# A change to a kernel

A Trainium2 kernel in Tile for eight cores. Each change is traced through the code before it is run; then its result is given, and at the end why.

## The inputs

From the reference program:

~~~python
kernel_name = 'mk_flamingo_gated_d1_seqx_r8_426a03'
~~~

The reference program's inputs, by name, type and shape, before any split over the cores:

~~~text
x: bfloat16 [8, 128, 128]
ctx_1024: bfloat16 [8, 128, 128]
fside_Bx1xSxS2_0: bfloat16 [8, 1, 128, 128]
g_xattn: bfloat16 [1]
g_ffn: bfloat16 [1]
L0_xattn_Wq: bfloat16 [1024, 128]
L0_xattn_Wk: bfloat16 [1024, 128]
L0_xattn_Wv: bfloat16 [1024, 128]
L0_xattn_Wo: bfloat16 [128, 1024]
L0_ffn_shared_gate: bfloat16 [256, 128]
L0_ffn_shared_up: bfloat16 [256, 128]
L0_ffn_shared_down: bfloat16 [128, 256]
L0_ffn_gate_w: bfloat16 [8, 128, 256]
L0_ffn_up_w: bfloat16 [8, 128, 256]
L0_ffn_down_w: bfloat16 [8, 256, 128]
L0_ffn_router_w: bfloat16 [8, 128]
L0_ffn_routing_bias: bfloat16 [8]
~~~

## The kernel

This version passes the check below.

~~~python
import numpy as np
import concourse.bass as bass
import concourse.tile as tile
from concourse import mybir
F32 = mybir.dt.float32
F16 = mybir.dt.float16
BF = mybir.dt.bfloat16
U32 = mybir.dt.uint32
ACTF = mybir.ActivationFunctionType
ALU = mybir.AluOpType
AX = mybir.AxisListType
ET = mybir.EngineType
_ALL = ("core_a", "core_b", "hbm")
def input_shard_spec():
    return {
        "x": (_ALL, None, None),
        "ctx_1024": (_ALL, None, None),
        "fside_Bx1xSxS2_0": (_ALL, None, None, None),
    }
def kernel(tc, ins, outs):
    nc = tc.nc
    out = outs[0]
    P = 128
    with (
        nc.allow_low_precision(reason="hi/lo split operands"),
        tc.tile_pool(name="c", bufs=1) as cp,
        tc.tile_pool(name="ps", bufs=1, space=bass.MemoryType.PSUM) as pb,
        tc.manual_schedule(engines={ET.PE, ET.DVE, ET.Activation, ET.Pool, ET.SP}),
    ):
        def bank(i, shape, dt=F32, name="b"):
            return pb.tile(shape, dt, name=name, tag=f"b{i}")
        def c(shape, dt, name):
            return cp.tile(shape, dt, name=name, tag=name)
        mm = nc.tensor.matmul
        tr = nc.tensor.transpose
        x_bf = c([P, P], BF, "x_bf")
        ctx_bf = c([P, P], BF, "ctx_bf")
        mask_bf = c([P, P], BF, "mask_bf")
        nc.sync.dma_start(x_bf[:], ins["x"][0])
        nc.scalar.dma_start(ctx_bf[:], ins["ctx_1024"][0])
        wkT = c([P, 1, 1024], BF, "wkT")
        wqT = c([P, 1, 1024], BF, "wqT")
        wvT = c([P, 1, 1024], BF, "wvT")
        woT = c([P, 8, P], BF, "woT")
        nc.sync.dma_start_transpose(wkT[:], ins["L0_xattn_Wk"][:, :])
        nc.sync.dma_start_transpose(wqT[:], ins["L0_xattn_Wq"][:, :])
        nc.sync.dma_start_transpose(wvT[:], ins["L0_xattn_Wv"][:, :])
        nc.sync.dma_start_transpose(woT[:], ins["L0_xattn_Wo"][:, :])
        sgT = c([P, 1, 256], BF, "sgT")
        suT = c([P, 1, 256], BF, "suT")
        sdT = c([P, 2, P], BF, "sdT")
        gw = c([P, 8, 256], BF, "gw")
        uw = c([P, 8, 256], BF, "uw")
        dw = c([P, 8, 2, P], BF, "dw")
        nc.sync.dma_start(gw[:], ins["L0_ffn_gate_w"].rearrange("e h i -> h e i"))
        nc.sync.dma_start_transpose(sgT[:], ins["L0_ffn_shared_gate"][:, :])
        nc.sync.dma_start_transpose(suT[:], ins["L0_ffn_shared_up"][:, :])
        nc.sync.dma_start_transpose(sdT[:], ins["L0_ffn_shared_down"][:, :])
        nc.sync.dma_start(uw[:], ins["L0_ffn_up_w"].rearrange("e h i -> h e i"))
        nc.sync.dma_start(dw[:], ins["L0_ffn_down_w"].rearrange("e (i t) h -> i e t h", t=2))
        rw = c([8, P], BF, "rw")
        gg = c([P, 2], BF, "gg")
        rb = c([P, 8], BF, "rb")
        nc.gpsimd.dma_start(mask_bf[:], ins["fside_Bx1xSxS2_0"][0, 0])
        ones = c([P, P], F32, "ones")
        nc.gpsimd.memset(ones[:], 1.0)
        id32 = c([P, P], F32, "id32")
        nc.gpsimd.affine_select(out=id32[:], in_=ones[:], pattern=[[-1, P]], base=0,
                                channel_multiplier=1, compare_op=ALU.is_equal, fill=0.0)
        idb = c([P, P], BF, "idb")
        nc.gpsimd.tensor_copy(idb[:], id32[:])
        nidb = c([P, P], BF, "nidb")
        nc.gpsimd.tensor_scalar(out=nidb[:], in0=id32[:], scalar1=-1.0, scalar2=None, op0=ALU.mult)
        epst = c([P, 1], F32, "epst")
        nc.gpsimd.memset(epst[:], 1e-5)
        nc.gpsimd.dma_start(rw[:], ins["L0_ffn_router_w"][:, :])
        nc.gpsimd.dma_start(gg[:, 0:1], ins["g_xattn"][:].unsqueeze(0).to_broadcast([P, 1]))
        nc.gpsimd.dma_start(gg[:, 1:2], ins["g_ffn"][:].unsqueeze(0).to_broadcast([P, 1]))
        nc.gpsimd.dma_start(rb[:], ins["L0_ffn_routing_bias"][:].unsqueeze(0).to_broadcast([P, 8]))
        id16 = c([P, P], F16, "id16")
        nc.gpsimd.tensor_copy(id16[:], id32[:])
        one16 = c([P, 1], F16, "one16")
        nc.gpsimd.memset(one16[:], 1.0)
        iota = c([P, 8], F32, "iota")
        for e in range(8):
            nc.gpsimd.memset(iota[:, e:e + 1], float(e))
        cm = c([P, 8], F32, "cm")
        nc.gpsimd.memset(cm[:], float(np.exp(-1.0)))
        wm = c([P, 512], BF, "wm")
        nc.vector.memset(wm[:], 0.0)
        nc.scalar.preload_act_table_set("natural_log_exp_and_others")
        wps = bank(1, [P, 512], name="warm")
        def warm(n, cols=512):
            for _ in range(n):
                mm(wps[:, 0:cols], wm[:, 0:P], wm[:, 0:cols], start=True, stop=True)
        warm(5)
        st1 = c([P, 6], F32, "st1")
        nc.vector.bn_stats(st1[:], x_bf[:])
        mv1 = c([P, 2], F32, "mv1")
        nc.vector.bn_aggr(mv1[:], st1[:])
        lv1 = c([P, 1], F32, "lv1")
        nc.scalar.activation(lv1[:], mv1[:, 1:2], ACTF.Ln, bias=epst[:])
        rs1 = c([P, 1], F32, "rs1")
        nc.scalar.activation(rs1[:], lv1[:], ACTF.Exp, scale=-0.5)
        S = [None] * 4
        def masks(b):
            S[b] = bank(2 + b, [P, 4, P], name="S")
            mm(S[b][:], nidb[:], mask_bf[:].unsqueeze(1).to_broadcast([P, 4, P]),
               start=True, stop=False, skip_group_check=True)
        ctp = bank(6, [P, P], BF, "ctp")
        tr(ctp[:], ctx_bf[:], idb[:])
        ctxT = c([P, P], BF, "ctxT")
        nc.vector.tensor_copy(ctxT[:], ctp[:])
        xn = c([P, P], F32, "xn")
        nc.vector.tensor_scalar(out=xn[:], in0=x_bf[:], scalar1=mv1[:, 0:1], scalar2=rs1[:],
                                op0=ALU.subtract, op1=ALU.mult)
        masks(0)
        masks(1)
        Kf = c([P, 8, P], F32, "Kf")
        Qf = c([P, 8, P], F32, "Qf")
        VT = c([P, 8, P], F16, "VT")
        xtp = bank(7, [P, P], F32, "xtp")
        tr(xtp[:], xn[:], id32[:])
        def proj(b, w, half, rhs):
            ps = bank(b, [P, 4, P], name="pj")
            for i in range(4):
                cc = half * 4 + i
                for j, r in enumerate(rhs):
                    mm(ps[:, i, :], w[:, 0, cc * P:(cc + 1) * P], r, start=(j == 0), stop=(j == len(rhs) - 1))
            return ps
        xh = c([P, P], F16, "xh")
        xl = c([P, P], F16, "xl")
        nc.scalar.copy(xh[:], xtp[:])
        nc.vector.tensor_tensor(out=xl[:], in0=xtp[:], in1=xh[:], op=ALU.subtract)
        kp0 = proj(0, wkT, 0, [ctxT[:]])
        nc.scalar.copy(Kf[:, 0:4, :], kp0[:])
        rst = c([8, 6], F32, "rst")
        nc.vector.bn_stats(rst[:], rw[:])
        rmv = c([8, 2], F32, "rmv")
        nc.vector.bn_aggr(rmv[:], rst[:])
        rwc = c([8, P], F32, "rwc")
        nc.vector.tensor_scalar(out=rwc[:], in0=rw[:], scalar1=rmv[:, 0:1], scalar2=None, op0=ALU.subtract)
        masks(2)
        qp0 = proj(6, wqT, 0, [xh[:], xl[:]])
        nc.scalar.activation(Qf[:, 0:4, :], qp0[:], ACTF.Copy, scale=-1.0)
        kp1 = proj(1, wkT, 1, [ctxT[:]])
        nc.vector.tensor_copy(Kf[:, 4:8, :], kp1[:])
        qp1 = proj(7, wqT, 1, [xh[:], xl[:]])
        nc.scalar.activation(Qf[:, 4:8, :], qp1[:], ACTF.Copy, scale=-1.0)
        def qk(p, lo, hi):
            for i in range(lo, hi):
                for par in range(2):
                    r = slice(64 * par, 64 * par + 64)
                    cc = 4 * p + i
                    mm(S[2 * p + par][:, i, :], Qf[r, cc, :], Kf[r, cc, :],
                       start=False, stop=False, skip_group_check=True)
        mn = c([P, 4, 4], BF, "mn")
        def rowmin(b):
            nc.vector.tensor_reduce(out=mn[:, b, :], in_=S[b][:], axis=AX.X, op=ALU.min)
        def submin(b):
            mm(S[b][:], nidb[:], mn[:, b, :].unsqueeze(2).to_broadcast([P, 4, P]),
               start=False, stop=True, skip_group_check=True)
        E = [c([P, 4, P], F16, f"E{b}") for b in range(4)]
        def expo(b):
            nc.scalar.activation(E[b][:], S[b][:], ACTF.Exp, scale=-1.0)
        VW = [c([P, 4, P], F16, f"VW{b}") for b in range(4)]
        vps = {}
        def vwo(p, bk):
            for par in range(2):
                vps[2 * p + par] = bank(bk + par, [P, 4, P], name="vw")
            for i in range(4):
                for par in range(2):
                    r = slice(64 * par, 64 * par + 64)
                    mm(vps[2 * p + par][:, i, :], VT[r, 4 * p + i, :], woT[r, 4 * p + i, :], start=True, stop=True)
        vt0 = proj(0, wvT, 0, [ctxT[:]])
        nc.scalar.copy(VT[:, 0:4, :], vt0[:])
        rwt = bank(6, [P, 8], name="rwt")
        tr(rwt[:], rwc[:], id32[0:8, 0:8])
        rwT = c([P, 8], F32, "rwT")
        nc.vector.tensor_copy(rwT[:], rwt[:])
        e2 = c([P, 2], F32, "e2")
        nc.scalar.activation(e2[:], gg[:], ACTF.Exp, scale=2.0)
        nc.gpsimd.tensor_scalar(out=e2[:], in0=e2[:], scalar1=1.0, scalar2=None, op0=ALU.add)
        tg = c([P, 2], F32, "tg")
        qk(0, 0, 4)
        masks(3)
        qk(1, 0, 4)
        rowmin(0)
        rowmin(1)
        submin(0)
        expo(0)
        vt1 = proj(1, wvT, 1, [ctxT[:]])
        rowmin(2)
        submin(1)
        expo(1)
        nc.scalar.copy(VT[:, 4:8, :], vt1[:])
        vwo(0, 6)
        rowmin(3)
        ETs = [c([P, 4, P], F16, f"ET{b}") for b in range(4)]
        def etrans(b):
            t = bank(2 + b, [P, 4, P], F16, name="etp")
            for i in range(4):
                tr(t[:, i, :], E[b][:, i, :], id16[:])
            return t[:]
        sbank = [6, 6, 0, 1]
        stile = {}
        def pv(b):
            Y = bank(2 + b, [P, 4, P], name="Y")
            if sbank[b] not in stile:
                stile[sbank[b]] = bank(sbank[b], [P, 16], name="ssum")
            ss = stile[sbank[b]]
            for i in range(4):
                mm(ss[:, 4 * b + i:4 * b + i + 1], ETs[b][:, i, :], one16[:], start=True, stop=True)
                mm(Y[:, i, :], ETs[b][:, i, :], VW[b][:, i, :], start=True, stop=True)
            r = c([P, 4], F32, f"r{b}")
            nc.vector.reciprocal(r[:], ss[:, 4 * b:4 * b + 4])
            Ys = c([P, 4, P], F16, f"Ys{b}")
            nc.vector.tensor_tensor(out=Ys[:], in0=Y[:], in1=r[:].unsqueeze(2).to_broadcast([P, 4, P]), op=ALU.mult)
            return Ys
        def yacc(b, Ys):
            for i in range(4):
                mm(y[:], id16[:], Ys[:, i, :], start=(b == 0 and i == 0), stop=(b == 3 and i == 3))
        mine = c([P, P], BF, "mine")
        every = c([P, 8, P], BF, "every")
        with tc.collective(replica_groups=[list(range(8))], shared_outs=[every[:]], sems=1) as col:
            t0 = etrans(0)
            submin(2)
            nc.vector.tensor_copy(ETs[0][:], t0)
            expo(2)
            t1 = etrans(1)
            vwo(1, 0)
            submin(3)
            nc.scalar.copy(VW[0][:], vps[0][:])
            nc.vector.tensor_copy(VW[1][:], vps[1][:])
            nc.vector.tensor_copy(ETs[1][:], t1)
            expo(3)
            y = bank(7, [P, P], name="y")
            Ys0 = pv(0)
            t2 = etrans(2)
            nc.scalar.copy(VW[2][:], vps[2][:])
            Ys1 = pv(1)
            nc.scalar.copy(ETs[2][:], t2)
            t3 = etrans(3)
            nc.scalar.copy(VW[3][:], vps[3][:])
            nc.scalar.copy(ETs[3][:], t3)
            yacc(0, Ys0)
            Ys2 = pv(2)
            yacc(1, Ys1)
            Ys3 = pv(3)
            nc.vector.reciprocal(tg[:], e2[:])
            nc.gpsimd.tensor_scalar(out=tg[:], in0=tg[:], scalar1=-2.0, scalar2=1.0, op0=ALU.mult, op1=ALU.add)
            wps = bank(6, [P, 512], name="warm2")
            yacc(2, Ys2)
            warm(2, 256)
            yacc(3, Ys3)
            warm(2, 256)
            x1 = c([P, P], F32, "x1")
            nc.vector.scalar_tensor_tensor(out=x1[:], in0=y[:], scalar=tg[:, 0:1], in1=x_bf[:],
                                           op0=ALU.mult, op1=ALU.add)
            x1p = bank(0, [P, P], name="x1p")
            tr(x1p[:], x1[:], id32[:])
            st2 = c([P, 6], F32, "st2")
            nc.vector.bn_stats(st2[:], x1[:])
            mv2 = c([P, 2], F32, "mv2")
            nc.vector.bn_aggr(mv2[:], st2[:])
            x1T = c([P, P], F32, "x1T")
            nc.vector.tensor_copy(x1T[:], x1p[:])
            lv2 = c([P, 1], F32, "lv2")
            nc.scalar.activation(lv2[:], mv2[:, 1:2], ACTF.Ln, bias=epst[:])
            rs2 = c([P, 1], F32, "rs2")
            nc.scalar.activation(rs2[:], lv2[:], ACTF.Exp, scale=-0.5)
            nc.scalar.preload_act_table_set("silu_and_others")
            warm(2, 256)
            lg = bank(1, [P, 8], name="lg")
            mm(lg[:], x1T[:], rwT[:], start=True, stop=True)
            warm(2, 256)
            xn2 = c([P, P], F16, "xn2")
            nc.vector.tensor_scalar(out=xn2[:], in0=x1[:], scalar1=mv2[:, 0:1], scalar2=rs2[:],
                                    op0=ALU.subtract, op1=ALU.mult)
            x2p = bank(2, [P, P], F16, "x2p")
            tr(x2p[:], xn2[:], id16[:])
            warm(1, 256)
            l = c([P, 8], F32, "l")
            nc.vector.scalar_tensor_tensor(out=l[:], in0=lg[:], scalar=rs2[:], in1=rb[:],
                                           op0=ALU.mult, op1=ALU.add)
            xT = c([P, P], F16, "xT")
            nc.vector.tensor_copy(xT[:], x2p[:])
            en = c([P, 8], F32, "en")
            nc.gpsimd.tensor_tensor(out=en[:], in0=cm[:], in1=l[:], op=ALU.pow)
            def gu(gb, ub, gws, uws, q):
                n = len(gws)
                G = bank(gb, [P, n, P], name="G")[:]
                U = bank(ub, [P, n, P], name="U")[:]
                for i in range(n):
                    mm(G[:, i, :], gws[i], xT[:], start=True, stop=True)
                sg = c([P, 4, P], F16, f"sg{q}")
                nc.scalar.activation(sg[:, 0:n, :], G, ACTF.Silu)
                for i in range(n):
                    mm(U[:, i, :], uws[i], xT[:], start=True, stop=True)
                return U, sg
            def act(U, sg, n, q):
                h = c([P, 4, P], F16, f"h{q}")
                nc.vector.tensor_tensor(out=h[:, 0:n, :], in0=U, in1=sg[:, 0:n, :], op=ALU.mult)
                return h
            def pair_gu(gb, ub, q):
                es = [(2 * q + a, hb) for a in range(2) for hb in range(2)]
                return gu(gb, ub, [gw[:, e, hb::2] for e, hb in es], [uw[:, e, hb::2] for e, hb in es], q)
            def down(db, q, h):
                D = bank(db, [P, 2, P], name="D")
                for a in range(2):
                    for hb in range(2):
                        mm(D[:, a, :], h[:, 2 * a + hb, :], dw[:, 2 * q + a, hb, :], start=(hb == 0), stop=(hb == 1))
                return D
            def scale(q, D):
                t = c([P, 2, P], F16, f"cb{q}")
                for a in range(2):
                    nc.scalar.activation(t[:, a, :], D[:, a, :], ACTF.Copy, scale=w[:, 2 * q + a:2 * q + a + 1])
                return t
            def combine(q, t):
                for a in range(2):
                    mm(y2[:], id16[:], t[:, a, :], start=False, stop=(q == 2 and a == 1))
            Us, sgs = gu(3, 4, [sgT[:, 0, 0:128], sgT[:, 0, 128:256]], [suT[:, 0, 0:128], suT[:, 0, 128:256]], 4)
            U0, g0 = pair_gu(5, 0, 0)
            hs = act(Us, sgs, 2, 4)
            U1, g1 = pair_gu(1, 6, 1)
            U2, g2 = pair_gu(2, 3, 2)
            y2 = bank(7, [P, P], name="y2")
            for hb in range(2):
                mm(y2[:], hs[:, hb, :], sdT[:, hb, :], start=(hb == 0), stop=False)
            pr = c([P, 8], F32, "pr")
            nc.gpsimd.tensor_scalar(out=en[:], in0=en[:], scalar1=1.0, scalar2=None, op0=ALU.add)
            h0 = act(U0, g0, 4, 0)
            nc.vector.reciprocal(pr[:], en[:])
            D0 = down(0, 0, h0)
            U3, g3 = pair_gu(5, 4, 3)
            h1 = act(U1, g1, 4, 1)
            top = c([P, 8], F32, "top")
            idx = c([P, 8], U32, "idx")
            nc.vector.max(out=top[:], in_=pr[:])
            nc.vector.max_index(out=idx[:], in_max=top[:], in_values=pr[:])
            den = c([P, 1], F32, "den")
            nc.vector.tensor_tensor(out=den[:], in0=top[:, 0:1], in1=top[:, 1:2], op=ALU.add)
            idf = c([P, 2], F32, "idf")
            nc.gpsimd.tensor_copy(idf[:], idx[:, 0:2])
            rden = c([P, 1], F32, "rden")
            nc.vector.reciprocal(rden[:], den[:])
            ma = c([P, 8], F32, "ma")
            mb = c([P, 8], F32, "mb")
            nc.gpsimd.tensor_scalar(out=ma[:], in0=iota[:], scalar1=idf[:, 1:2], scalar2=None, op0=ALU.is_equal)
            nc.gpsimd.tensor_scalar(out=mb[:], in0=iota[:], scalar1=idf[:, 0:1], scalar2=None, op0=ALU.is_equal)
            nc.gpsimd.tensor_tensor(out=ma[:], in0=ma[:], in1=mb[:], op=ALU.add)
            h2 = act(U2, g2, 4, 2)
            w = c([P, 8], F32, "w")
            nc.vector.scalar_tensor_tensor(out=w[:], in0=ma[:], scalar=rden[:], in1=pr[:],
                                           op0=ALU.mult, op1=ALU.mult)
            D1 = down(1, 1, h1)
            wt = c([P, 2], F32, "wt")
            nc.gpsimd.tensor_scalar(out=wt[:], in0=w[:, 6:8], scalar1=tg[:, 1:2], scalar2=None, op0=ALU.mult)
            s0 = scale(0, D0)
            s1 = scale(1, D1)
            h3 = act(U3, g3, 4, 3)
            D2 = down(2, 2, h2)
            s2 = scale(2, D2)
            combine(0, s0)
            combine(1, s1)
            D3 = down(6, 3, h3)
            combine(2, s2)
            acc = c([P, P], F32, "acc")
            nc.vector.scalar_tensor_tensor(out=acc[:], in0=D3[:, 0, :], scalar=wt[:, 0:1], in1=x1[:],
                                           op0=ALU.mult, op1=ALU.add)
            nc.vector.scalar_tensor_tensor(out=acc[:], in0=D3[:, 1, :], scalar=wt[:, 1:2], in1=acc[:],
                                           op0=ALU.mult, op1=ALU.add)
            nc.vector.scalar_tensor_tensor(out=mine[:], in0=y2[:], scalar=tg[:, 1:2], in1=acc[:],
                                           op0=ALU.mult, op1=ALU.add)
            (recv,) = col.sems
            inc = col.remote_dma_broadcast_einops(every[:], mine[:], remote_sem=recv,
                                                  repeat="R (p k) f -> S (R p) k f", sizes={"k": 8})
            col.wait_inc(recv, inc, acquire=[every[:]])
        nc.sync.dma_start(out=out.rearrange("r (p k) f -> (r p) k f", k=8), in_=every[:])
~~~

## The check

Each version is built for the chip and then run in the instruction-level simulator with its race detector on. The run must end, and the outputs must be finite and agree with the reference within bounds. A version can fail by a data race, a semaphore race, a deadlock, NaN or inf, wrong values, a read of memory that it has not written, or a refusal by the build. The simulator fills memory that was never written with NaN and refuses most reads of bytes that still belong to an earlier tile. Tile gives a tile its slot at its first write; tiles of one tag take their slots in the order in which the code first writes them, while other ready work may be reordered; a deadlock over slots is found when the kernel is built.

## Change 1, to the kernel above

~~~diff
--- before.py
+++ after.py
@@ -172,28 +172,24 @@
                 for par in range(2):
                     r = slice(64 * par, 64 * par + 64)
                     mm(vps[2 * p + par][:, i, :], VT[r, 4 * p + i, :], woT[r, 4 * p + i, :], start=True, stop=True)
-        vt0 = proj(0, wvT, 0, [ctxT[:]])
-        nc.scalar.copy(VT[:, 0:4, :], vt0[:])
-        rwt = bank(6, [P, 8], name="rwt")
-        tr(rwt[:], rwc[:], id32[0:8, 0:8])
-        rwT = c([P, 8], F32, "rwT")
-        nc.vector.tensor_copy(rwT[:], rwt[:])
         e2 = c([P, 2], F32, "e2")
         nc.scalar.activation(e2[:], gg[:], ACTF.Exp, scale=2.0)
         nc.gpsimd.tensor_scalar(out=e2[:], in0=e2[:], scalar1=1.0, scalar2=None, op0=ALU.add)
         tg = c([P, 2], F32, "tg")
         qk(0, 0, 4)
+        vt0 = proj(0, wvT, 0, [ctxT[:]])
+        nc.scalar.copy(VT[:, 0:4, :], vt0[:])
+        vt1 = proj(1, wvT, 1, [ctxT[:]])
+        nc.scalar.copy(VT[:, 4:8, :], vt1[:])
         masks(3)
         qk(1, 0, 4)
         rowmin(0)
         rowmin(1)
         submin(0)
         expo(0)
-        vt1 = proj(1, wvT, 1, [ctxT[:]])
         rowmin(2)
         submin(1)
         expo(1)
-        nc.scalar.copy(VT[:, 4:8, :], vt1[:])
         vwo(0, 6)
         rowmin(3)
         ETs = [c([P, 4, P], F16, f"ET{b}") for b in range(4)]
@@ -204,55 +200,75 @@
             return t[:]
         sbank = [6, 6, 0, 1]
         stile = {}
-        def pv(b):
-            Y = bank(2 + b, [P, 4, P], name="Y")
+        rr = {}
+        def sums(b):
             if sbank[b] not in stile:
                 stile[sbank[b]] = bank(sbank[b], [P, 16], name="ssum")
             ss = stile[sbank[b]]
             for i in range(4):
                 mm(ss[:, 4 * b + i:4 * b + i + 1], ETs[b][:, i, :], one16[:], start=True, stop=True)
+            rr[b] = c([P, 4], F32, f"r{b}")
+            nc.vector.reciprocal(rr[b][:], ss[:, 4 * b:4 * b + 4])
+        Ys = [c([P, 4, P], F16, f"Ys{b}") for b in range(4)]
+        def pv(b, lo=0, hi=4, bk=None):
+            Y = bank(2 + b if bk is None else bk, [P, 4, P], name="Y")
+            for i in range(lo, hi):
                 mm(Y[:, i, :], ETs[b][:, i, :], VW[b][:, i, :], start=True, stop=True)
-            r = c([P, 4], F32, f"r{b}")
-            nc.vector.reciprocal(r[:], ss[:, 4 * b:4 * b + 4])
-            Ys = c([P, 4, P], F16, f"Ys{b}")
-            nc.vector.tensor_tensor(out=Ys[:], in0=Y[:], in1=r[:].unsqueeze(2).to_broadcast([P, 4, P]), op=ALU.mult)
-            return Ys
-        def yacc(b, Ys):
+            return Y
+        def ymul(b, Y, lo=0, hi=4):
+            nc.vector.tensor_tensor(out=Ys[b][:, lo:hi, :], in0=Y[:, lo:hi, :],
+                                    in1=rr[b][:, lo:hi].unsqueeze(2).to_broadcast([P, hi - lo, P]), op=ALU.mult)
+        def yacc(b):
             for i in range(4):
-                mm(y[:], id16[:], Ys[:, i, :], start=(b == 0 and i == 0), stop=(b == 3 and i == 3))
+                mm(y[:], id16[:], Ys[b][:, i, :], start=(b == 0 and i == 0), stop=(b == 3 and i == 3))
         mine = c([P, P], BF, "mine")
-        every = c([P, 8, P], BF, "every")
-        with tc.collective(replica_groups=[list(range(8))], shared_outs=[every[:]], sems=1) as col:
+        every = [c([P, 4, P], BF, f"every{hf}") for hf in range(2)]
+        with tc.collective(replica_groups=[list(range(8))], shared_outs=[every[0][:], every[1][:]], sems=2) as col:
             t0 = etrans(0)
+            nc.vector.tensor_copy(VW[0][:], vps[0][:])
             submin(2)
+            expo(2)
             nc.vector.tensor_copy(ETs[0][:], t0)
-            expo(2)
             t1 = etrans(1)
             vwo(1, 0)
             submin(3)
-            nc.scalar.copy(VW[0][:], vps[0][:])
-            nc.vector.tensor_copy(VW[1][:], vps[1][:])
+            expo(3)
+            nc.scalar.copy(VW[1][:], vps[1][:])
             nc.vector.tensor_copy(ETs[1][:], t1)
-            expo(3)
             y = bank(7, [P, P], name="y")
-            Ys0 = pv(0)
             t2 = etrans(2)
+            sums(0)
+            Y0 = pv(0)
+            t3 = etrans(3)
+            sums(1)
+            Y1 = pv(1)
+            ymul(0, Y0)
+            nc.scalar.copy(ETs[2][:], t2)
             nc.scalar.copy(VW[2][:], vps[2][:])
-            Ys1 = pv(1)
-            nc.scalar.copy(ETs[2][:], t2)
-            t3 = etrans(3)
+            nc.scalar.copy(ETs[3][:], t3)
             nc.scalar.copy(VW[3][:], vps[3][:])
-            nc.scalar.copy(ETs[3][:], t3)
-            yacc(0, Ys0)
-            Ys2 = pv(2)
-            yacc(1, Ys1)
-            Ys3 = pv(3)
+            ymul(1, Y1)
+            sums(2)
+            yacc(0)
+            Y2 = pv(2)
+            ymul(2, Y2)
+            rwt = bank(6, [P, 8], name="rwt")
+            tr(rwt[:], rwc[:], id32[0:8, 0:8])
+            yacc(1)
+            sums(3)
+            rwT = c([P, 8], F32, "rwT")
+            nc.vector.tensor_copy(rwT[:], rwt[:])
+            Y3 = pv(3, 0, 2)
+            Y3b = pv(3, 2, 4, 2)
+            ymul(3, Y3, 0, 2)
+            for i in range(2, 4):
+                nc.scalar.activation(Ys[3][:, i, :], Y3b[:, i, :], ACTF.Copy, scale=rr[3][:, i:i + 1])
             nc.vector.reciprocal(tg[:], e2[:])
             nc.gpsimd.tensor_scalar(out=tg[:], in0=tg[:], scalar1=-2.0, scalar2=1.0, op0=ALU.mult, op1=ALU.add)
             wps = bank(6, [P, 512], name="warm2")
-            yacc(2, Ys2)
-            warm(2, 256)
-            yacc(3, Ys3)
+            yacc(2)
+            warm(1, 256)
+            yacc(3)
             warm(2, 256)
             x1 = c([P, P], F32, "x1")
             nc.vector.scalar_tensor_tensor(out=x1[:], in0=y[:], scalar=tg[:, 0:1], in1=x_bf[:],
@@ -277,7 +293,7 @@
             xn2 = c([P, P], F16, "xn2")
             nc.vector.tensor_scalar(out=xn2[:], in0=x1[:], scalar1=mv2[:, 0:1], scalar2=rs2[:],
                                     op0=ALU.subtract, op1=ALU.mult)
-            x2p = bank(2, [P, P], F16, "x2p")
+            x2p = bank(4, [P, P], F16, "x2p")
             tr(x2p[:], xn2[:], id16[:])
             warm(1, 256)
             l = c([P, 8], F32, "l")
@@ -285,8 +301,19 @@
                                            op0=ALU.mult, op1=ALU.add)
             xT = c([P, P], F16, "xT")
             nc.vector.tensor_copy(xT[:], x2p[:])
-            en = c([P, 8], F32, "en")
-            nc.gpsimd.tensor_tensor(out=en[:], in0=cm[:], in1=l[:], op=ALU.pow)
+            top = c([P, 8], F32, "top")
+            idx = c([P, 8], U32, "idx")
+            en = c([P, 2], F32, "en")
+            nc.vector.max(out=top[:], in_=l[:])
+            nc.gpsimd.tensor_tensor(out=en[:], in0=cm[:, 0:2], in1=top[:, 0:2], op=ALU.pow)
+            nc.vector.max_index(out=idx[:], in_max=top[:], in_values=l[:])
+            nc.gpsimd.tensor_scalar(out=en[:], in0=en[:], scalar1=1.0, scalar2=None, op0=ALU.add)
+            idf = c([P, 2], F32, "idf")
+            nc.vector.tensor_copy(idf[:], idx[:, 0:2])
+            ma = c([P, 8], F32, "ma")
+            mb = c([P, 8], F32, "mb")
+            nc.vector.tensor_scalar(out=ma[:], in0=iota[:], scalar1=idf[:, 0:1], scalar2=None, op0=ALU.is_equal)
+            nc.vector.tensor_scalar(out=mb[:], in0=iota[:], scalar1=idf[:, 1:2], scalar2=None, op0=ALU.is_equal)
             def gu(gb, ub, gws, uws, q):
                 n = len(gws)
                 G = bank(gb, [P, n, P], name="G")[:]
@@ -319,51 +346,41 @@
             def combine(q, t):
                 for a in range(2):
                     mm(y2[:], id16[:], t[:, a, :], start=False, stop=(q == 2 and a == 1))
-            Us, sgs = gu(3, 4, [sgT[:, 0, 0:128], sgT[:, 0, 128:256]], [suT[:, 0, 0:128], suT[:, 0, 128:256]], 4)
+            Us, sgs = gu(3, 2, [sgT[:, 0, 0:128], sgT[:, 0, 128:256]], [suT[:, 0, 0:128], suT[:, 0, 128:256]], 4)
             U0, g0 = pair_gu(5, 0, 0)
             hs = act(Us, sgs, 2, 4)
             U1, g1 = pair_gu(1, 6, 1)
-            U2, g2 = pair_gu(2, 3, 2)
+            U2, g2 = pair_gu(4, 3, 2)
             y2 = bank(7, [P, P], name="y2")
             for hb in range(2):
                 mm(y2[:], hs[:, hb, :], sdT[:, hb, :], start=(hb == 0), stop=False)
-            pr = c([P, 8], F32, "pr")
-            nc.gpsimd.tensor_scalar(out=en[:], in0=en[:], scalar1=1.0, scalar2=None, op0=ALU.add)
+            pr = c([P, 2], F32, "pr")
+            nc.vector.reciprocal(pr[:], en[:])
             h0 = act(U0, g0, 4, 0)
-            nc.vector.reciprocal(pr[:], en[:])
+            den = c([P, 1], F32, "den")
+            nc.vector.tensor_tensor(out=den[:], in0=pr[:, 0:1], in1=pr[:, 1:2], op=ALU.add)
             D0 = down(0, 0, h0)
-            U3, g3 = pair_gu(5, 4, 3)
-            h1 = act(U1, g1, 4, 1)
-            top = c([P, 8], F32, "top")
-            idx = c([P, 8], U32, "idx")
-            nc.vector.max(out=top[:], in_=pr[:])
-            nc.vector.max_index(out=idx[:], in_max=top[:], in_values=pr[:])
-            den = c([P, 1], F32, "den")
-            nc.vector.tensor_tensor(out=den[:], in0=top[:, 0:1], in1=top[:, 1:2], op=ALU.add)
-            idf = c([P, 2], F32, "idf")
-            nc.gpsimd.tensor_copy(idf[:], idx[:, 0:2])
+            U3, g3 = pair_gu(5, 2, 3)
             rden = c([P, 1], F32, "rden")
             nc.vector.reciprocal(rden[:], den[:])
-            ma = c([P, 8], F32, "ma")
-            mb = c([P, 8], F32, "mb")
-            nc.gpsimd.tensor_scalar(out=ma[:], in0=iota[:], scalar1=idf[:, 1:2], scalar2=None, op0=ALU.is_equal)
-            nc.gpsimd.tensor_scalar(out=mb[:], in0=iota[:], scalar1=idf[:, 0:1], scalar2=None, op0=ALU.is_equal)
-            nc.gpsimd.tensor_tensor(out=ma[:], in0=ma[:], in1=mb[:], op=ALU.add)
+            h1 = act(U1, g1, 4, 1)
+            nc.vector.tensor_scalar(out=pr[:], in0=pr[:], scalar1=rden[:], scalar2=None, op0=ALU.mult)
+            nc.vector.tensor_scalar(out=mb[:], in0=mb[:], scalar1=pr[:, 1:2], scalar2=None, op0=ALU.mult)
+            w = c([P, 8], F32, "w")
+            nc.vector.scalar_tensor_tensor(out=w[:], in0=ma[:], scalar=pr[:, 0:1], in1=mb[:],
+                                           op0=ALU.mult, op1=ALU.add)
+            D1 = down(1, 1, h1)
             h2 = act(U2, g2, 4, 2)
-            w = c([P, 8], F32, "w")
-            nc.vector.scalar_tensor_tensor(out=w[:], in0=ma[:], scalar=rden[:], in1=pr[:],
-                                           op0=ALU.mult, op1=ALU.mult)
-            D1 = down(1, 1, h1)
             wt = c([P, 2], F32, "wt")
             nc.gpsimd.tensor_scalar(out=wt[:], in0=w[:, 6:8], scalar1=tg[:, 1:2], scalar2=None, op0=ALU.mult)
             s0 = scale(0, D0)
             s1 = scale(1, D1)
             h3 = act(U3, g3, 4, 3)
-            D2 = down(2, 2, h2)
+            D2 = down(4, 2, h2)
             s2 = scale(2, D2)
             combine(0, s0)
+            D3 = down(6, 3, h3)
             combine(1, s1)
-            D3 = down(6, 3, h3)
             combine(2, s2)
             acc = c([P, P], F32, "acc")
             nc.vector.scalar_tensor_tensor(out=acc[:], in0=D3[:, 0, :], scalar=wt[:, 0:1], in1=x1[:],
@@ -372,8 +389,13 @@
                                            op0=ALU.mult, op1=ALU.add)
             nc.vector.scalar_tensor_tensor(out=mine[:], in0=y2[:], scalar=tg[:, 1:2], in1=acc[:],
                                            op0=ALU.mult, op1=ALU.add)
-            (recv,) = col.sems
-            inc = col.remote_dma_broadcast_einops(every[:], mine[:], remote_sem=recv,
-                                                  repeat="R (p k) f -> S (R p) k f", sizes={"k": 8})
-            col.wait_inc(recv, inc, acquire=[every[:]])
-        nc.sync.dma_start(out=out.rearrange("r (p k) f -> (r p) k f", k=8), in_=every[:])
+            incs = []
+            for hf in range(2):
+                incs.append(col.remote_dma_broadcast_einops(every[hf][:], mine[64 * hf:64 * hf + 64, :],
+                                                            remote_sem=col.sems[hf],
+                                                            repeat="R (p k) f -> S (R p) k f", sizes={"k": 4}))
+            for hf in range(2):
+                col.wait_inc(col.sems[hf], incs[hf], acquire=[every[hf][:]])
+        ov = out.rearrange("r (h p k) f -> h r p (k f)", h=2, k=4)
+        for hf in range(2):
+            nc.sync.dma_start(out=ov[hf], in_=every[hf][:].rearrange("(r p) k f -> r p (k f)", r=8))
~~~

### Trace

1. The diff, hunk by hunk.
 - Projections: `vt0` (bank 0) and `vt1` (bank 1) move to just after `qk(0, 0, 4)`. The router transpose `rwt` (bank 6) leaves this place.
 - `pv` splits into `sums`, `pv` and `ymul`. `Ys` becomes a list, `rr` a dict. `every` becomes two [128,4,128] tiles with `sems=2`.
 - Attention tail: new order of copies. Head group 3 is split into `Y3` (bank 5) and `Y3b` (bank 2). `rwt` goes to bank 6 after `sums(2)`. One warm call is shorter.
 - `x2p` goes from bank 2 to bank 4.
 - Router: top-2 is taken on `l`; `en` and `pr` become [P,2]; the index work moves to DVE.
 - FFN banks: shared U 4→2, G2 2→4, U3 4→2, D2 2→4. `D3` is issued before `combine(1, s1)`.
 - Broadcast in two halves, two waits, two output DMAs through `ov`.

2. Banks 0 and 1, one slot per tag. Does any old tile have an accessor after its successor's first write? Bank 0: `kp0` (read by the `Kf[:, 0:4]` copy), `vt0` (read at once by the VT copy), `vps[2]` (read by `copy(VW[2])`), `ssum` of `sums(2)` (its reciprocal), `x1p` (read into `x1T`), U0 (read by `h0`), D0 (read by `scale(0, D0)`). Bank 1: warm, `kp1`, `vt1`, `vps[3]`, `ssum` of `sums(3)`, `lg`, G1, D1. `copy(VW[3], vps[3])` stands before `sums(3)`, and `lg` is read by `l` before `pair_gu(1, 6, 1)`. Every last reader precedes the next writer.

3. Banks 2 and 3. Bank 2: S0, `t0` (read by `tensor_copy(ETs[0][:], t0)`), Y0 (read by `ymul(0, Y0)`), Y3b (read by two ACT instructions), shared U (read by `hs`), U3 (read by `h3`). Is `ymul(0, Y0)` before `pv(3, 2, 4, 2)`? Yes, it follows `Y1 = pv(1)` directly. `hs = act(Us, ...)` precedes `pair_gu(5, 2, 3)`. Bank 3: S1, `t1`, Y1 with `ymul(1, Y1)`, shared G with its Silu, then U2. In order.

4. Banks 4 and 5. Bank 4: S2 read by `expo(2)`, `t2` read by `copy(ETs[2][:], t2)` before `Y2 = pv(2)`, Y2 read by `ymul(2, Y2)`, `x2p` read into `xT`, G2 read by Silu, D2 after `h2` and read by `scale(2, D2)`. Bank 5: S3, `t3` copied before `Y3`, Y3 read by `ymul(3, Y3, 0, 2)`, G0, G3. In order.

5. Banks 6 and 7. Bank 6: `ctp`, `qp0`, `vps[0]` (DVE copy at the head of the block), `ssum` for b=0 and 1, `rwt`, warm2, U1, D3. `stile[6]` is last touched by the reciprocal in `sums(1)`; `tr(rwt...)` comes later. The `rwT` copy precedes `wps = bank(6, ...)`. `h1` reads U1 before `down(6, 3, h3)`. Bank 7: `vps[1]` is read by `copy(VW[1])` before `yacc(0)`, and `y` is read into `x1` before y2's first matmul. No slot cycle arises, since each dependence points backward in the text.

6. Are all operands written first? `sums(0)` needs ETs[0], copied earlier. `pv(1)` needs VW[1] and ETs[1], both copied before `y = bank(7...)`. `pv(2)` and `sums(2)` follow the ETs[2] and VW[2] copies. `etrans(2)` follows `expo(2)`; `etrans(3)` follows `expo(3)`. `rwT` is read by `mm(lg...)` later. VT[:, 0:4] is written before `vwo(0, 6)`, VT[:, 4:8] before `vwo(1, 0)`.

7. The split of group 3: `pv(3, 0, 2)` writes columns 0 and 1 of Y3, and `ymul` reads 0:2. `pv(3, 2, 4, 2)` writes slots 2 and 3 of Y3b, and ACT reads i=2,3. The unwritten halves are never read. Ys[3][:, 0:2] comes from DVE and 2:4 from ACT, so all four slots exist before `yacc(3)`. The scale is a [128,1] fp32 SBUF operand, which the Trainium skill's ScalarE page allows. The same factor 1/sum is applied.

8. Accumulation bits. The Trainium skill's PSUM page says a start matmul clears bits over the bank and written quadrants, not data. `y` is alone in bank 7 from `yacc(0)` to `yacc(3)`; interleaved matmuls go to banks 0, 1, 2, 4, 5, 6. y2 is likewise alone, and D3 in bank 6 between combines leaves it intact. In `ssum`, columns 0–3 hold finished data when `sums(1)` clears bits, so nothing is lost. Same-bank PE/DVE pairs inside that tile are serialised by the bank tracking.

9. Does the new router give the same weights? Before: p = 1/(1+e^-l), the top two of p, w = p/(p0+p1) on those. Now the top two of `l` are taken; the sigmoid is increasing, so they are the same experts. `en` = e^-top plus 1, `pr` its reciprocal, `den` their sum, `pr` times `rden`. `ma` matches idf 0 and takes pr0; `mb` matches idf 1 and takes pr1. Example: top 2.0 and 1.0 give 0.881 and 0.731, weights 0.547 and 0.453, as before. `cm[:, 0:2]` is written by the Pool memset. `max_index` receives all 8 values of `top`. No Pool operand is in PSUM. Both SBUF inputs of the new two-input DVE ops start at partition 0.

10. Broadcast. For hf=1 the source is `mine[64:128]`, 64 rows split as p=16, k=4; the destination is (R p)=128 partitions, k=4, f=128, exactly `every1`. Rank 3, row 64+4·5+2=90 lands in partition 53, k=2. Each half has its own semaphore and its own increment in `incs`, and `wait_inc` acquires its own tile. Can one half's increment satisfy the other wait? No: `col.sems[hf]` differs.

11. Output. `ov[hf]` is [8,16,512] with steps 16384, 512, 1. The source is `every[hf]` viewed as `(r p) k f -> r p (k f)`: steps of 16 partitions and then 1 partition. Index check: partition 53 gives r=3, p=5; row 64·1+4·5+2=90. Values match. The DRAM side covers both halves without overlap.

12. Does that SBUF pattern break the DMA rule? The Trainium skill's DMA page warns that a non-leading dim stepping whole partitions mis-addresses, because the DGE takes the partition from dim 0 only. Carried as three dims, this source would be hit. However r steps 16 rows and p has count 16 with step one row, so the two fold exactly into [row,128] with 512 contiguous elements. The warned form `p k f` from `(k p) f` cannot fold. The DRAM side cannot fold (16·512 is not 16384). The printed lines do not show whether the two sides are folded separately. The passing broadcast already splits source partitions as `(p k)` with p and k adjacent, a view of the same foldable kind. The risk remains but is modest.

13. Weighing: slots, operand lifetimes, accumulation, router algebra and the half layout all close. The riskiest access is the final read of `every[hf]` through the split partition view. The line supporting it is `rearrange("(r p) k f -> r p (k f)", r=8)`, whose first two dims are one uniform walk over 128 partitions. The forecast is a pass, with a refusal or wrong addressing at that DMA as the leftover risk.

Verdict before the run: it passes the check (chance of passing: 80 in 100).

### Result

The version read memory that it had not written, or went out of bounds.

~~~text
concourse.bass_interp.WorkerFailure: Worker process crashed during simulation: 1 (exit code 1), 2 (exit code 1), 3 (exit code 1), 4 (exit code 1), 5 (exit code 1), 6 (exit code 1), 7 (exit code 1), 8 (exit code 1)
Worker 1 raised ValueError: every0_306: access pattern [[8192, 8], [1, 8192]] at element offset 0, with 2-byte elements, spans bytes [0, 16384) of each partition, counted from the tensor's first byte there, but the tensor's bytes there are [0, 1024). On trn2 a run past the end does not wrap into the next partition: it lands on whatever is allocated after the tensor in the same one. Keep the access inside the tensor, or allocate one tensor that covers the whole range
(The other workers' errors are in this exception's `raised`, and on stderr.)
~~~

## Trying a fix

Step 12's risk is real: the view `(r p) k f -> r p (k f)` reached the run as [[8192, 8], [1, 8192]], since 16·512 = 8192, against 512 elements, 1024 bytes, per partition of `every0_306`. The same line serves `every[1]`. Each r block gets its own DMA.

~~~diff
--- before.py
+++ after.py
@@ -399,3 +399,5 @@
         ov = out.rearrange("r (h p k) f -> h r p (k f)", h=2, k=4)
         for hf in range(2):
-            nc.sync.dma_start(out=ov[hf], in_=every[hf][:].rearrange("(r p) k f -> r p (k f)", r=8))
+            for r in range(8):
+                nc.sync.dma_start(out=ov[hf, r],
+                                  in_=every[hf][16 * r:16 * r + 16, :, :].rearrange("p k f -> p (k f)"))
~~~

Each of the 16 DMAs reads 16 partitions through dim 0 with 512 contiguous elements in each, which is exactly the tile's row, and writes the [16, 512] block `ov[hf, r]`. Together they cover all rows once. The reads still lie in tiles acquired by `wait_inc`. The remaining risks are the larger number of DMAs and a later value or race fault in the reordered body that the crash hid; both look small. Chance of passing: 85 in 100.

The patched version passed the check.

The run confirms the cause and the patch, though the patched version was not run on a chip. The patch cures the fault: both halves, both semaphores and every row of the output stay. It gives up one store per half for 16 in all. Halves interleaved as `r (p h k)` would let r and p fold in DRAM. No run tested that.

## Why change 1 failed

The rule that decides is in the Trainium skill's SBUF and DMA pages: partitions come from dim 0 alone, and a later dim runs on along the same partition. The three-dim form breaks it too, since p steps one row. Before the change, the store read `every[:]` with the partition alone in dim 0 and kept `(r p)` on the DRAM side.

A chip would be harmed. The DMA page's trn2 measurements say that such a source reads whatever is allocated after the tensor, so `out` would receive unrelated bytes. This kernel was not run on a chip.

The trace in hindsight. Step 12 went wrong. It cited the right rule, then played the risk down to "modest" with "the two fold exactly into [row,128] with 512 contiguous elements". That assumed the outward fold, r with p. The inward fold, p with (k f), is equally exact in flat steps.

The step also said "The DRAM side cannot fold". Its r and p cannot, but its p and (k f) can, giving [16384, 8], [1, 8192]. So both sides share the inner run, and nothing printed favoured the outward fold. As written, the view already does what the cited warning forbids. Step 13 rests its forecast of a pass on the same assumption when it calls the first two dims "one uniform walk over 128 partitions".

The comparison with the broadcast's `(p k)` proved nothing about `dma_start`, since how that helper lowers its source is not printed. Step 11 checked flat row indices only, which do not test partition addressing. The mapping it checked is right, and the patched version, which keeps it, passed. Steps 10 and 11 both miscount the row: 64+4·5+2 is 86, not 90. That slip is harmless.

Step 8 lists bank 0 among the banks used between `yacc(0)` and `yacc(3)`. `sums(2)` precedes `yacc(0)`, so bank 0 is not among them; this is harmless. The run of the patched version showed no second fault.

To carry over. When the SBUF operand of a `dma_start` is rearranged so that the partition axis splits into two dims, write out its [step, count] pairs. Reject it if any dim after the first steps whole rows or runs past the end of the tensor's row, even where the flat indices match and an outward fold looks possible. A destination walked through a DGE shape register may step partitions in later dims. Compute operands too take their partitions from dim 0 alone.
